# A change to a kernel

A Trainium2 kernel in raw Bass. Each change is traced through the code before it is run; then its result is given, and at the end why.

## The inputs

From the reference program:

~~~python
kernel_name = 'mk_decoder_postln_d1_seqx_r4_ed4d60'
~~~

The reference program's inputs, by name, type and shape:

~~~text
x: float32 [4, 512, 256]
ctx_1024: float32 [4, 512, 256]
L0_attn_Wq: float32 [256, 256]
L0_attn_Wk: float32 [256, 256]
L0_attn_Wv: float32 [256, 256]
L0_attn_Wo: float32 [256, 256]
L0_attn_gamma: float32 [16]
L0_ffn_weight: float32 [256, 256]
L0_ffn_bias: float32 [256]
~~~

## The kernel

This version passes the check below. Parts that the changes do not touch are left out, as marked.

~~~python
import concourse.bass as bass
from concourse import mybir
from contextlib import ExitStack
F32, F32R, BF16, I16 = mybir.dt.float32, mybir.dt.float32r, mybir.dt.bfloat16, mybir.dt.int16
ALU = mybir.AluOpType
ACT = mybir.ActivationFunctionType
AX = mybir.AxisListType
B, S, E, H = 4, 512, 256, 16
D = E // H
P = 128
T = S // P
C = E // P
HC = H // C
SCALE = D ** -0.5
EPS = 1e-5
FP8_MAX = 448.0
Q_PIECE = (0, 0, 0, 1, 1, 2)
K_PIECE = (0, 1, 2, 0, 1, 0)
BLOCKS = len(Q_PIECE)
NORM = BLOCKS * D
ONES = NORM + 6
WAYS = 2
SCORES = 3 * H // WAYS
SLOTS = 8
GROUP = 4
PACK = 1280
KEY_AT = {3: 0, 2: 512, 0: 896, 1: 1024}
CTX_AT = {0: 0, 1: 512, 3: 896, 2: 1024}
TWO_ONES = 1.0 + 0x3F80 * 2.0 ** -23
def past(n):
    return n + 1
def head(n):
    g, q = n // GROUP, n % GROUP
    return HC * (g // 2) + 2 * q + g % 2
def decoder_layer(nc, x, ctx_in, Wq, Wk, Wv, Wo, gamma, weight, bias, out):
    es = ExitStack()
    with es:
        def sb(name, shape, dt=F32):
            return es.enter_context(nc.sbuf_tensor(name, shape, dt))
        def ps(name, shape):
            return es.enter_context(nc.psum_tensor(name, shape, F32))
        def sem(name):
            return es.enter_context(nc.semaphore(name))
        x_rows = x.rearrange("b (t p) e -> p (b t) e", p=P)
        ctx_rows = ctx_in.rearrange("b (t p) e -> p (b t) e", p=P)
        out_rows = out.rearrange("b (t p) e -> p (b t) e", p=P)
        piece_dram = nc.dram_tensor("piece_dram", [B * 2 * C, P, 3, S], BF16).ap()
        norm_dram = nc.dram_tensor("norm_dram", [B * 2, H, 3, S], BF16).ap()
        w_low = {n: sb(n + "_low", [P, C, E], F32R) for n in ("wq", "wk", "wv")}
        wo_sb = sb("wo_sb", [P, C, E])
        ident = sb("ident", [P, P])
# ... lines 52 to 63 left out
        xT_low = sb("xT_low", [P, C, S], F32R)
        w_high = {n: sb(n + "_high", [P, C, E], F32R) for n in ("wq", "wk", "wv")}
        cT = sb("cT", [P, C, S])
        piece = sb("piece", [P, 4, 3, S], BF16)
        rest = sb("rest", [P, 4, S])
        square = sb("square", [P, 4, S])
        n_piece = sb("n_piece", [P, 3, S], BF16)
        n_rest = sb("n_rest", [P, S])
        q_stack = sb("q_stack", [P, H, S], BF16)
        k_stack = sb("k_stack", [P, H, S], BF16)
        v_sb = sb("v_sb", [P, T, H, 2 * D])
        e_sb = sb("e_sb", [P, SLOTS, PACK])
        gram = sb("gram", [P, PACK])
# ... lines 77 to 95 left out
        s_ps = [ps(f"s_ps{i}", [P, 2 * S]) for i in range(WAYS)]
        z_ps = ps("z_ps", [P, S])
        o_ps = ps("o_ps", [P, S])
# ... lines 99 to 107 left out
        piece_st = [sem(f"piece_st{u}") for u in range(4)]
        norm_st = sem("norm_st")
        stack_ld = [sem(f"stack_ld{c}") for c in range(C)]
        norm_ld = [sem(f"norm_ld{c}") for c in range(C)]
        out_st = sem("out_st")
        ones_set = sem("ones_set")
        k_ones_set = sem("k_ones_set")
        const_pool = sem("const_pool")
# ... lines 116 to 121 left out
        cT_mm = sem("cT_mm")
        gram_mm = sem("gram_mm")
        qk_mm = sem("qk_mm")
        exp_free = sem("exp_free")
        wo_mm = sem("wo_mm")
        xat_mm = sem("xat_mm")
        x2T_mm = sem("x2T_mm")
        wT_mm = sem("wT_mm")
        ffn_mm = sem("ffn_mm")
        xT_act = sem("xT_act")
        piece1 = sem("piece1")
        squared = sem("squared")
        piece2 = sem("piece2")
        norm1 = sem("norm1")
        norm2 = sem("norm2")
        exp_done = sem("exp_done")
        oT_act = sem("oT_act")
        cT_act = sem("cT_act")
# ... lines 140 to 145 left out
        w_tops = sem("w_tops")
        w_parts = sem("w_parts")
        rest_dve = sem("rest_dve")
        piece3 = sem("piece3")
        norm_rest = sem("norm_rest")
        norm3 = sem("norm3")
        clamped = sem("clamped")
        cT_dve = sem("cT_dve")
        added = sem("added")
# ... lines 155 to 185 left out
        def _(sp):
# ... lines 187 to 193 left out
            def cell_of(pb, u):
                return bass.ds(4 * pb + 2 * (u % 2) + u // 2, 1)
            def store(pb, u):
                sp.wait_ge(piece2, 4 * pb + u + 1)
                sp.wait_ge(piece3, 4 * pb + u + 1)
                sp.dma_start(piece_dram[cell_of(pb, u)].rearrange("a p i s -> p (a i) s"), piece[:, u]).then_inc(piece_st[u], 16)
            def load(pb, u, first):
                side, c = u % 2, u // 2
                if u == 0:
                    sp.wait_ge(ones_set, 1)
                    sp.wait_ge(k_ones_set, 1)
                if not first:
                    sp.wait_ge(qk_mm, SCORES * (pb - 1) + SCORES // 2 * (c + 1))
                sp.wait_ge(piece_st[u], 16 * (pb + 1))
                stack, pieces = ((q_stack, Q_PIECE), (k_stack, K_PIECE))[side]
                src = piece_dram[cell_of(pb, u)].rearrange("a (h d) i s -> i d (a h) s", d=D)
                for r, i in enumerate(pieces):
                    sp.dma_start(stack[r * D:(r + 1) * D, c * HC:(c + 1) * HC, :], src[i]).then_inc(stack_ld[c], 16)
            def norms_out(pb):
                sp.wait_ge(norm2, pb + 1)
                sp.wait_ge(norm3, pb + 1)
                cell = bass.ds(2 * pb, 2)
                for c in range(C):
                    for side in range(2):
                        at = 64 * c + 32 * side
                        sp.dma_start(norm_dram[cell].rearrange("(w a) h i s -> w h (a i) s", w=2)[side, c * HC:(c + 1) * HC],
                                     n_piece[at:at + HC]).then_inc(norm_st, 16)
            def norms_back(pb, c):
                sp.wait_ge(norm_st, 64 * (pb + 1))
                src = norm_dram[bass.ds(2 * pb, 2)].rearrange("(w a) h i s -> w i (a h) s", w=2)
                for side, stack in enumerate((q_stack, k_stack)):
                    sp.dma_start(stack[NORM + 3 * side:NORM + 3 * side + 3, c * HC:(c + 1) * HC, :],
                                 src[side, :, c * HC:(c + 1) * HC]).then_inc(norm_ld[c], 16)
            def residual(b):
                sp.wait_ge(added, past(4 * b))
                sp.dma_start(x_res[:], x_rows[:, bass.ds(T * b, T), :]).then_inc(x_res_ld, 16)
            def rows_in(n):
                sp.wait_ge(xT_mm, 2 * n + 2)
                sp.dma_start(x_in[:], x_rows[:, bass.ds(T * (n + 1), T), :]).then_inc(x_in_ld, 16)
            def context_in(n):
                sp.wait_ge(cT_mm, 2 * n)
                sp.dma_start(c_in[:], ctx_rows[:, bass.ds(T * n, T), :]).then_inc(c_in_ld, 16)
# ... lines 236 to 266 left out
        def _(pe):
            mm, tr = nc.tensor.matmul, nc.tensor.transpose
            def x_transposed(pb, c, close):
                pe.wait_ge(x_in_ld, 16 * (pb + 1))
                if close:
                    pe.wait_ge(added, past(4 * (pb - 2) + c + 1))
                elif pb == 1:
                    pe.wait_ge(gram_act, 3 - c)
                for t in range(T):
                    last = tr(m_ps[c][:, t * P:(t + 1) * P], x_in[:, t, c * P:(c + 1) * P], ident[:])
                last.then_inc(xT_mm, 1)
            def project(pb, u, bank, close):
                side, c = u % 2, u // 2
                if u == 0:
                    pe.wait_ge(x_parts, 2 * pb + 2)
                elif bank is m_ps[1] and u == 2:
                    if close:
                        pe.wait_ge(added, past(4 * (pb - 2) + 4))
                    else:
                        pe.wait_ge(squared, 4 * pb + 2)
                        pe.wait_ge(rest_dve, 4 * pb + 2)
                elif bank is m_ps[0] and u == 3:
                    if close:
                        pe.wait_ge(x2T_act, past(pb - 1))
                    else:
                        pe.wait_ge(squared, 4 * pb + 1)
                        pe.wait_ge(rest_dve, 4 * pb + 1)
                name = ("wq", "wk")[side]
                n = 0
                for k in range(C):
                    for w, a in ((w_high[name], xT_high), (w_high[name], xT_low), (w_low[name], xT_high)):
                        last = mm(bank[:, 0:S], w[:, k, c * P:(c + 1) * P], a[:, k, :],
                                  start=(n == 0), stop=(n == 3 * C - 1))
                        n += 1
                last.then_inc(proj_mm, 1)
            def norms(pb, close, bank=m_ps[1]):
                pe.wait_ge(squared, 4 * pb + 4)
                pe.wait_ge(rest_dve, 4 * pb + 4)
                if close:
                    pe.wait_ge(x2T_dve, past(pb - 1))
                for c in range(C):
                    for side in range(2):
                        at = 64 * c + 32 * side
                        last = mm(bank[at:at + 32, :], norm_w[:, c, :], square[:, 2 * c + side, :], start=True, stop=True)
                last.then_inc(norm_mm, 1)
            def values(pb, n, first=False):
                if n == 0 and not first:
                    pe.wait_ge(norm_rest, pb + 1)
                    pe.wait_ge(gram_act, 3 * pb)
                for t in (2 * n, 2 * n + 1):
                    i = 0
                    for k in range(C):
                        for a, w in ((xT_high, w_high["wv"]), (xT_high, w_low["wv"]), (xT_low, w_high["wv"])):
                            last = mm(m_ps[n][:, (t % 2) * E:(t % 2 + 1) * E], a[:, k, t * P:(t + 1) * P],
                                      w[:, k, :], start=(i == 0), stop=(i == 3 * C - 1))
                            i += 1
                last.then_inc(v_mm, 1)
            def ctx_transposed(n, c, prep, first=False):
                pe.wait_ge(c_in_ld, 16 * (n + 1))
                if first:
                    pe.wait_ge(v_act, c + 1)
                elif not prep:
                    pe.wait_ge((x2T_act, x2T_dve)[c], past(n))
                elif c == 0:
                    pe.wait_ge(squared, 4 * n + 8)
                    pe.wait_ge(rest_dve, 4 * n + 8)
                else:
                    pe.wait_ge(norm_rest, n + 2)
                for t in range(T):
                    last = tr(m_ps[c][:, t * P:(t + 1) * P], c_in[:, t, c * P:(c + 1) * P], ident[:])
                last.then_inc(cT_mm, 1)
            def context_gram(n, i):
                if i == 0:
                    pe.wait_ge(cT_act, n + 1)
                    pe.wait_ge(cT_dve, n + 1)
                if i == 2:
                    pe.wait_ge(gram_act, 3 * n + 1)
                for j in ((0,), (1, 3), (2,))[i]:
                    w, at = S - P * j, CTX_AT[j] - i * S
                    for k in range(C):
                        last = mm(m_ps[i % 2][:, at:at + w], cT[:, k, j * P:(j + 1) * P],
                                  cT[:, k, j * P:S], start=(k == 0), stop=(k == C - 1))
                last.then_inc(gram_mm, 1)
            def distances(b, p, parts=(0, 1, 2), first=False):
                if p in (0, HC // 2) and 0 in parts:
                    c = p // (HC // 2)
                    pe.wait_ge(norm_ld[c], 32 * (b + 1))
                    pe.wait_ge(stack_ld[c], 32 * BLOCKS * (b + 1))
                for i in parts:
                    if not (first and p == 0):
                        pe.wait_ge(exp_done, SCORES * b + 3 * (p - 1) + i + 1)
                    for h, j in ((i, 3), (i, 2), (i, 0)) if i < 2 else ((0, 1), (1, 1)):
                        w, n = P * (j + 1), head(2 * p + h)
                        dst = s_ps[h][:, KEY_AT[j]:KEY_AT[j] + w] if i < 2 else z_ps[:, h * w:(h + 1) * w]
                        last = mm(dst, k_stack[:, n, j * P:(j + 1) * P], q_stack[:, n, 0:w], start=True, stop=True)
                    last.then_inc(qk_mm, 1)
            def attend(b, g, js=(3, 2, 1, 0)):
                if js[0] == 3:
                    pe.wait_ge(masked, H * b + GROUP * (g + 1))
                    if g == 0:
                        pe.wait_ge(v_act, 2 * b + 2)
                        pe.wait_ge(oT_act, past(2 * b))
                    if g == 2:
                        pe.wait_ge(oT_act, past(2 * b + 1))
                for j in js:
                    w = P * (j + 1)
                    for q in range(GROUP):
                        slot = (GROUP * g + q) % SLOTS
                        last = mm(o_ps[32 * q:32 * q + 32, 0:w], v_sb[:, j, head(GROUP * g + q), :], e_sb[:, slot, KEY_AT[j]:KEY_AT[j] + w],
                                  start=(g % 2 == 0 and j == 3), stop=(g % 2 == 1 and j == 0))
                if js[-1] == 0:
                    last.then_inc(exp_free, 1)
            def project_out(b, p, scores):
                if scores:
                    pe.wait_ge(v_act, 2 * b + 3 + p)
                else:
                    pe.wait_ge(gram_act, 3 * b + 3)
                pe.wait_ge(oT_act, past(2 * b + 2))
                for t in (2 * p, 2 * p + 1):
                    for c in range(C):
                        last = mm(m_ps[p][:, (t % 2) * E:(t % 2 + 1) * E], oT[:, c, t * P:(t + 1) * P],
                                  wo_sb[:, c, :], start=(c == 0), stop=(c == C - 1))
                last.then_inc(wo_mm, 1)
            def attend_context(b, p, prep):
                if p == 0:
                    pe.wait_ge(gram_masked, b + 1)
                if prep:
                    pe.wait_ge(squared, 4 * b + 9 + p)
                    pe.wait_ge(rest_dve, 4 * b + 9 + p)
                for t in (2 * p, 2 * p + 1):
                    pe.wait_ge(normed, 8 * b + t + 1)
                    for j in range(t + 1):
                        at = CTX_AT[j] + P * (t - j)
                        last = mm(m_ps[p][:, (t % 2) * E:(t % 2 + 1) * E], gram[:, at:at + P], x1[:, j, :],
                                  start=(j == 0), stop=(j == t))
                last.then_inc(xat_mm, 1)
            def x2_transposed(b, c, prep):
                if prep and c == 1:
                    pe.wait_ge(squared, 4 * b + 11)
                    pe.wait_ge(rest_dve, 4 * b + 11)
                pe.wait_ge(normed, 8 * b + 8)
                for t in range(T):
                    last = tr(m_ps[c][:, t * P:(t + 1) * P], x2[:, t, c * P:(c + 1) * P], ident[:])
                last.then_inc(x2T_mm, 1)
            def period(n, close, scores, prep):
# ... lines 412 to 416 left out
                if close:
                    project_out(n - 1, 0, scores)
                if scores:
                    distances(n, 2, (0,))
                if close:
                    project_out(n - 1, 1, scores)
                if scores:
                    distances(n, 2, (1, 2))
                    distances(n, 3, (0,))
                    attend(n, 0, (3,))
                if prep:
                    x_transposed(n + 1, 0, True)
                if scores:
                    distances(n, 3, (1,))
                if prep:
                    x_transposed(n + 1, 1, True)
                if scores:
                    attend(n, 0, (2, 1, 0))
                    distances(n, 3, (2,))
                if prep:
                    project(n + 1, 0, m_ps[0], True)
                    project(n + 1, 1, m_ps[1], True)
                if scores:
                    distances(n, 4, (0, 1))
                if close:
                    attend_context(n - 1, 0, prep)
                    attend_context(n - 1, 1, prep)
                if scores:
                    distances(n, 4, (2,))
                    distances(n, 5, (0, 1))
                    attend(n, 1, (3, 2))
                    distances(n, 5, (2,))
                if prep:
                    project(n + 1, 2, m_ps[1], True)
                if scores:
                    attend(n, 1, (1, 0))
                if close:
                    x2_transposed(n - 1, 0, prep)
                if scores:
                    distances(n, 6, (0,))
                if prep:
                    project(n + 1, 3, m_ps[0], True)
                if close:
                    x2_transposed(n - 1, 1, prep)
                if scores:
                    distances(n, 6, (1, 2))
                    distances(n, 7, (0,))
                if prep:
                    norms(n + 1, True)
                if scores:
                    ctx_transposed(n, 0, prep)
                    distances(n, 7, (1, 2))
                    attend(n, 2, (3,))
                    ctx_transposed(n, 1, prep)
                    attend(n, 2, (2, 1, 0))
# ... lines 472 to 499 left out
            last.then_inc(wT_mm, 1)
            project(1, 0, m_ps[0], False)
            project(1, 1, m_ps[1], False)
            distances(0, 0, (0, 1), first=True)
            pe.wait_ge(wT_dve, 1)
            distances(0, 0, (2,), first=True)
            distances(0, 1)
            distances(0, 2, (0, 1))
            project(1, 2, m_ps[1], False)
            distances(0, 2, (2,))
            distances(0, 3, (0,))
            project(1, 3, m_ps[0], False)
            distances(0, 3, (1, 2))
            distances(0, 4, (0,))
            attend(0, 0)
            distances(0, 4, (1,))
            norms(1, False)
            distances(0, 4, (2,))
            distances(0, 5, (0, 1))
            attend(0, 1, (3, 2))
            distances(0, 5, (2,))
            attend(0, 1, (1, 0))
            distances(0, 6)
            distances(0, 7)
            attend(0, 2)
# ... lines 525 to 547 left out
        def _(act):
            act_fn = nc.scalar.activation
            def x_transposed(pb, c):
                act.wait_ge(xT_mm, 2 * pb + c + 1)
                act.wait_ge(v_mm, 2 * pb)
                act_fn(xT_high[:, c, :], m_ps[c][:], ACT.Copy).then_inc(xT_act, 1)
# ... lines 554 to 557 left out
            def w_top(name, loaded, n):
                act.wait_ge(loaded, n)
                act_fn(w_high[name][:], w_raw[name], ACT.Copy).then_inc(w_tops, 1)
            def pieces(pb, u, bank):
                act.wait_ge(proj_mm, 4 * pb + u + 1)
                act.wait_ge(piece_st[u], 16 * pb)
                if u % 2 == 0:
                    act_fn(piece[:, u, 0, :], bank[:, 0:S], ACT.Copy, scale=q_scale[:, u // 2:u // 2 + 1]).then_inc(piece1, 1)
                else:
                    act_fn(piece[:, u, 0, :], bank[:, 0:S], ACT.Copy).then_inc(piece1, 1)
                act.wait_ge(norm_mm, pb)
                act_fn(square[:, u, :], bank[:, 0:S], ACT.Square).then_inc(squared, 1)
            def piece_2(pb, u):
                act.wait_ge(rest_dve, 4 * pb + u + 1)
                act_fn(piece[:, u, 1, :], rest[:, u, :], ACT.Copy).then_inc(piece2, 1)
            def norm_1(pb, bank=m_ps[1]):
                act.wait_ge(norm_mm, pb + 1)
                act.wait_ge(norm_st, 64 * pb)
                act_fn(n_piece[:, 0, :], bank[:], ACT.Copy).then_inc(norm1, 1)
            def norm_2(pb):
                act.wait_ge(norm_rest, pb + 1)
                act_fn(n_piece[:, 1, :], n_rest[:], ACT.Copy).then_inc(norm2, 1)
            def exps(b, p, parts=(0, 1, 2)):
                slot = 2 * p % SLOTS
                for i in parts:
                    act.wait_ge(qk_mm, SCORES * b + 3 * p + i + 1)
                    if p % 2 == 0 and i == 0:
                        act.wait_ge(exp_free, 4 * b + p // 2 + 1)
                    if i < 2:
                        act_fn(e_sb[:, slot + i, 0:2 * S], s_ps[i][:], ACT.Exp).then_inc(exp_done, 1)
                    else:
                        act_fn(e_sb[:, slot:slot + 2, 2 * S:PACK], z_ps[:].rearrange("p (h s) -> p h s", h=2),
                               ACT.Exp).then_inc(exp_done, 1)
            def heads_out(b, c):
                act.wait_ge(exp_free, 4 * b + 2 * c + 4)
                act.wait_ge(wo_mm, past(2 * b))
                act_fn(oT[:, c, :], o_ps[:], ACT.Copy).then_inc(oT_act, 1)
            def ctx_transposed(pb):
                act.wait_ge(cT_mm, 2 * pb + 1)
                act.wait_ge(gram_mm, 3 * pb)
                act_fn(cT[:, 0, :], m_ps[0][:], ACT.Copy).then_inc(cT_act, 1)
            def context_gram(pb, n):
                if n == 0:
                    act.wait_ge(xat_mm, past(2 * pb))
                act.wait_ge(gram_mm, 3 * pb + n + 1)
                a, z = n * S, min(n * S + S, PACK)
                act_fn(gram[:, a:z], m_ps[n % 2][:, 0:z - a], ACT.Copy).then_inc(gram_act, 1)
            def values(pb, n):
                act.wait_ge(exp_free, 4 * pb + 2)
                act.wait_ge(v_mm, 2 * pb + n + 1)
                for t in range(2):
                    dst = v_sb[:, 2 * n + t].rearrange("p (a r) (z d) -> p a r z d", r=2, z=2)
                    s = m_ps[n][:, t * E:(t + 1) * E].rearrange("p (a r d) -> p a r d", r=2, d=D)
                    for r in range(2):
                        last = act_fn(dst[:, :, r, r, :], s[:, :, r, :], ACT.Copy)
                last.then_inc(v_act, 1)
            def x2_transposed(b):
                act.wait_ge(x2T_mm, 2 * b + 1)
                act_fn(x2T[:, 0, bass.ds(S * b, S)], m_ps[0][:], ACT.Copy).then_inc(x2T_act, 1)
            def period(n, close, scores, prep):
# ... lines 618 to 632 left out
                if scores:
                    exps(n, 3, (2,))
                    exps(n, 4)
                if prep:
                    piece_2(n + 1, 0)
                    piece_2(n + 1, 1)
                if scores:
                    exps(n, 5)
                if prep:
# ... lines 642 to 650 left out
                    heads_out(n, 0)
                if prep:
                    norm_1(n + 1)
                    piece_2(n + 1, 2)
                    piece_2(n + 1, 3)
                    norm_2(n + 1)
                if scores:
                    ctx_transposed(n)
                    exps(n, 7)
# ... lines 660 to 669 left out
            pieces(0, 0, first_bank[0])
            pieces(0, 1, first_bank[1])
            pieces(0, 2, first_bank[2])
            piece_2(0, 0)
            piece_2(0, 1)
            pieces(0, 3, first_bank[3])
            act.wait_ge(const_pool, 3)
            values(0, 0)
            values(0, 1)
            piece_2(0, 2)
            ctx_transposed(0)
            piece_2(0, 3)
            norm_1(0, o_ps)
            context_gram(0, 0)
            norm_2(0)
            context_gram(0, 1)
            context_gram(0, 2)
            x_transposed(1, 0)
            x_transposed(1, 1)
            pieces(1, 0, m_ps[0])
            pieces(1, 1, m_ps[1])
            piece_2(1, 0)
            exps(0, 0)
            exps(0, 1)
            exps(0, 2)
            pieces(1, 2, m_ps[1])
            exps(0, 3)
            pieces(1, 3, m_ps[0])
            piece_2(1, 1)
            piece_2(1, 2)
            piece_2(1, 3)
            exps(0, 4, (0, 1))
            norm_1(1)
            exps(0, 4, (2,))
            exps(0, 5, (0, 1))
            norm_2(1)
            exps(0, 5, (2,))
            exps(0, 6)
            exps(0, 7)
# ... lines 709 to 718 left out
            def near(b):
                act_fn(x2_near[:, b], x2T[:, :, b * S:(b + 1) * S], ACT.Copy, scale=fin[:, 2:3]).then_inc(scaled, 1)
            def rows_in_scale(b):
                rows = x2b[:, T * b:T * (b + 1), :]
                act_fn(rows, rows, ACT.Copy, scale=fin[:, 5:6]).then_inc(rows_scaled, 1)
# ... lines 724 to 742 left out
        def _(dve):
            done = [0]
            def link(ins):
                done[0] += 1
                ins.then_inc(step, 1)
                dve.wait_ge(step, done[0])
            def x_split(pb, c):
                dve.wait_ge(xT_act, 2 * pb + c + 1)
                nc.vector.tensor_tensor(xT_low[:, c, :], m_ps[c][:], xT_high[:, c, :].bitcast(F32), ALU.subtract).then_inc(x_parts, 1)
            def w_rest(name, n):
                dve.wait_ge(w_tops, n)
                nc.vector.tensor_tensor(w_low[name][:], w_raw[name], w_high[name][:].bitcast(F32), ALU.subtract).then_inc(w_parts, 1)
            def rests(pb, u, bank):
                dve.wait_ge(piece1, 4 * pb + u + 1)
                dve.wait_ge(piece2, 4 * pb)
                scale = q_scale[:, u // 2:u // 2 + 1] if u % 2 == 0 else 1.0
                dve.wait_ge(squared, 4 * pb + u + 1)
                nc.vector.scalar_tensor_tensor(rest[:, u, :], bank[:, 0:S], scale, piece[:, u, 0, :],
                                               ALU.mult, ALU.subtract).then_inc(rest_dve, 1)
            def piece_3(pb, u):
                dve.wait_ge(piece2, 4 * pb + u + 1)
                nc.vector.tensor_tensor(piece[:, u, 2, :], rest[:, u, :], piece[:, u, 1, :], ALU.subtract).then_inc(piece3, 1)
            def norm_rests(pb, bank=m_ps[1]):
                dve.wait_ge(norm1, pb + 1)
                nc.vector.tensor_tensor(n_rest[:], bank[:], n_piece[:, 0, :], ALU.subtract).then_inc(norm_rest, 1)
            def norm_3(pb):
                dve.wait_ge(norm2, pb + 1)
                nc.vector.tensor_tensor(n_piece[:, 2, :], n_rest[:], n_piece[:, 1, :], ALU.subtract).then_inc(norm3, 1)
            def clamp(b, h):
                dve.wait_ge(exp_done, SCORES * b + 3 * (h // 2) + 3)
                e = e_sb[:, h % SLOTS, :]
                nc.vector.tensor_scalar(e, e, clamp_hi[:, head(h):head(h) + 1], clamp_lo[:, head(h):head(h) + 1],
                                        ALU.min, ALU.max).then_inc(clamped, 1)
            def ctx_transposed(pb):
                dve.wait_ge(cT_mm, 2 * pb + 2)
                dve.wait_ge(gram_mm, 3 * pb)
                nc.vector.tensor_copy(cT[:, 1, :], m_ps[1][:]).then_inc(cT_dve, 1)
# ... lines 780 to 792 left out
            def ln_var(p):
                nc.vector.tensor_scalar(var_eps[:, 2 * p:2 * p + 2], mean_var[:, 2 * p:2 * p + 2, 1], EPS, None,
                                        ALU.add).then_inc(var_ready, 1)
# ... lines 796 to 812 left out
            def ln_out(b, n, p):
                dst = (x1, x2)[n]
                if n == 0:
                    dve.wait_ge(xat_mm, past(2 * b))
                else:
                    dve.wait_ge(biased, past(b))
                dve.wait_ge(rstd_ready, 4 * b + 2 * n + p + 1)
                for t in range(2 * p, 2 * p + 2):
                    nc.vector.tensor_scalar(dst[:, t, :], y[:, t, :], mean_var[:, t, 0:1], rstd[:, t:t + 1],
                                            ALU.subtract, ALU.mult).then_inc(normed, 1)
            def x2_transposed(b):
                dve.wait_ge(x2T_mm, 2 * b + 2)
                nc.vector.tensor_copy(x2T[:, 1, bass.ds(S * b, S)], m_ps[1][:]).then_inc(x2T_dve, 1)
            def largest(b):
                dve.wait_ge(normed, 8 * b + 8)
                nc.vector.tensor_reduce(amax[:, bass.ds(b, 1)], x2[:], AX.XY, ALU.max,
                                        apply_absolute_value=True).then_inc(amax_dve, 1)
            def period(n, close, scores, prep):
# ... lines 831 to 859 left out
                if close:
                    ln_out(n - 1, 1, 0)
                    ln_out(n - 1, 1, 1)
                if prep:
                    piece_3(n + 1, 0)
                    piece_3(n + 1, 1)
                if scores:
                    clamp(n, 9)
                if prep:
# ... lines 869 to 879 left out
                    norm_rests(n + 1)
                if scores:
                    clamp(n, 12)
                if prep:
                    norm_3(n + 1)
                if scores:
                    ctx_transposed(n)
                    clamp(n, 13)
                if prep:
                    piece_3(n + 1, 2)
                if scores:
                    clamp(n, 14)
                    clamp(n, 15)
                if close:
                    largest(n - 1)
                if prep:
                    piece_3(n + 1, 3)
            def quantise(src, scale, near, tmp, t):
                link(nc.vector.tensor_scalar(tmp.bitcast(I16), near.bitcast(I16), 0x7F80, None, ALU.bitwise_and))
                link(nc.vector.tensor_scalar(tmp, tmp, 2.0 ** -6, 1.5 * 2.0 ** 20, ALU.max, ALU.mult))
                for c in range(C):
                    last = nc.vector.scalar_tensor_tensor(t[:, c], src[:, c], scale, tmp[:, c], ALU.mult, ALU.add)
                return last
# ... lines 903 to 914 left out
            def weight_transposed():
                dve.wait_ge(wT_mm, 1)
                nc.vector.tensor_copy(wT.rearrange("p c e -> p (c e)"), z_ps[:]).then_inc(wT_dve, 1)
            def weight_largest():
                dve.wait_ge(ffn_in, 32)
                nc.vector.tensor_reduce(amax[:, B:B + 1], wn, AX.XY, ALU.max, apply_absolute_value=True).then_inc(amax_dve, 1)
# ... lines 921 to 940 left out
            rests(0, 1, first_bank[1])
            rests(0, 2, first_bank[2])
            weight_largest()
            piece_3(0, 0)
            piece_3(0, 1)
            rests(0, 3, first_bank[3])
            ctx_transposed(0)
            piece_3(0, 2)
            norm_rests(0, o_ps)
            norm_3(0)
            piece_3(0, 3)
            x_split(1, 0)
            x_split(1, 1)
            weight_transposed()
# ... lines 955 to 964 left out
            rests(1, 3, m_ps[0])
            clamp(0, 6)
            clamp(0, 7)
            piece_3(1, 0)
            piece_3(1, 1)
            piece_3(1, 2)
            norm_rests(1)
            clamp(0, 8)
            piece_3(1, 3)
            clamp(0, 9)
            clamp(0, 10)
            norm_3(1)
            clamp(0, 11)
            clamp(0, 12)
            clamp(0, 13)
# ... lines 980 to 990 left out
            def quantised(b):
                dve.wait_ge(scaled, b + 1)
                quantise(x2T[:, :, b * S:(b + 1) * S], fin[:, 2:3], x2_near[:, b], magic[:, b], total[:, b]).then_inc(quant_parts, 1)
# ... lines 994 to 1022 left out
            PAIRS = B * T // 2
# ... lines 1024 to 1033 left out
        def _(pool):
# ... lines 1035 to 1097 left out
                            pattern=[[D, 32]], channel_multiplier=-1).then_inc(const_pool, 1)
            g.memset(v_sb[:], 0.0).then_inc(const_pool, 1)
            pool.wait_ge(const_pool, 3)
            g.memset(q_stack[NORM:P].bitcast(F32), TWO_ONES).then_inc(ones_set, 1)
            pool.wait_ge(ones_set, 1)
            g.memset(k_stack[NORM:P].bitcast(F32), 0.0).then_inc(const_pool, 1)
            pool.wait_ge(const_pool, 4)
            g.memset(k_stack[NORM:ONES].bitcast(F32), TWO_ONES).then_inc(k_ones_set, 1)
            pool.wait_ge(k_ones_set, 1)
            g.memset(neg_half[:], -0.5).then_inc(exp_free, 2)
            pool.wait_ge(amax_dve, 1)
            g.partition_all_reduce(fin[:, 1:2], amax[:, B:B + 1], P, bass.bass_isa.ReduceOp.max).then_inc(amax_all, 1)
# ... lines 1110 to 1139 left out
_INS = ["x", "ctx_1024", "L0_attn_Wq", "L0_attn_Wk", "L0_attn_Wv", "L0_attn_Wo", "L0_attn_gamma", "L0_ffn_weight",
        "L0_ffn_bias"]
def kernel(**inputs):
# ... lines 1143 to 1147 left out
    for name in _INS:
        a = _np.ascontiguousarray(inputs[name])
        arrays[f"in_{name}"] = a
        args.append(nc.dram_tensor(f"in_{name}", a.shape, mybir.dt.from_np(a.dtype), kind="ExternalInput").ap())
    out = nc.dram_tensor("out_x", (B, S, E), F32, kind="ExternalOutput").ap()
# ... lines 1153 to 1156 left out
~~~

## The check

Each version is built for the chip and then run in the instruction-level simulator with its race detector on. The run must end, and the outputs must be finite and agree with the reference within bounds. A version can fail by a data race, a semaphore race, a deadlock, NaN or inf, wrong values, a read of memory that it has not written, or a refusal by the build. The simulator fills memory that was never written with NaN and refuses most reads of bytes that still belong to an earlier tile.

## Change 1, to the kernel above

~~~diff
--- before.py
+++ after.py
@@ -14,11 +14,13 @@
 SCALE = D ** -0.5
 EPS = 1e-5
 FP8_MAX = 448.0
-Q_PIECE = (0, 0, 0, 1, 1, 2)
-K_PIECE = (0, 1, 2, 0, 1, 0)
+Q_PIECE = (0, 1, 0)
+K_PIECE = (0, 0, 1)
 BLOCKS = len(Q_PIECE)
 NORM = BLOCKS * D
-ONES = NORM + 6
+ROWS = NORM + 4
+HALF = P // 2
+QUAD = HC // 2
 WAYS = 2
 SCORES = 3 * H // WAYS
 SLOTS = 8
@@ -26,12 +28,16 @@
 PACK = 1280
 KEY_AT = {3: 0, 2: 512, 0: 896, 1: 1024}
 CTX_AT = {0: 0, 1: 512, 3: 896, 2: 1024}
-TWO_ONES = 1.0 + 0x3F80 * 2.0 ** -23
 def past(n):
     return n + 1
+def column(n):
+    return 2 * (n % 2) + n % GROUP // 2
+def stacked(n):
+    g = n // GROUP
+    return QUAD * (g // 2) + 2 * (n % GROUP // 2) + g % 2
 def head(n):
-    g, q = n // GROUP, n % GROUP
-    return HC * (g // 2) + 2 * q + g % 2
+    g = n // GROUP
+    return HC * (g // 2) + 2 * column(n) + g % 2
 def decoder_layer(nc, x, ctx_in, Wq, Wk, Wv, Wo, gamma, weight, bias, out):
     es = ExitStack()
     with es:
@@ -44,8 +50,8 @@
         x_rows = x.rearrange("b (t p) e -> p (b t) e", p=P)
         ctx_rows = ctx_in.rearrange("b (t p) e -> p (b t) e", p=P)
         out_rows = out.rearrange("b (t p) e -> p (b t) e", p=P)
-        piece_dram = nc.dram_tensor("piece_dram", [B * 2 * C, P, 3, S], BF16).ap()
-        norm_dram = nc.dram_tensor("norm_dram", [B * 2, H, 3, S], BF16).ap()
+        piece_dram = nc.dram_tensor("piece_dram", [B * 2 * C, P, 2, S], F32).ap()
+        norm_dram = nc.dram_tensor("norm_dram", [B * 2, H, 2, S], F32).ap()
         w_low = {n: sb(n + "_low", [P, C, E], F32R) for n in ("wq", "wk", "wv")}
         wo_sb = sb("wo_sb", [P, C, E])
         ident = sb("ident", [P, P])
@@ -64,13 +70,11 @@
         xT_low = sb("xT_low", [P, C, S], F32R)
         w_high = {n: sb(n + "_high", [P, C, E], F32R) for n in ("wq", "wk", "wv")}
         cT = sb("cT", [P, C, S])
-        piece = sb("piece", [P, 4, 3, S], BF16)
-        rest = sb("rest", [P, 4, S])
+        piece = sb("piece", [P, 4, 2, S], F32R)
         square = sb("square", [P, 4, S])
-        n_piece = sb("n_piece", [P, 3, S], BF16)
-        n_rest = sb("n_rest", [P, S])
-        q_stack = sb("q_stack", [P, H, S], BF16)
-        k_stack = sb("k_stack", [P, H, S], BF16)
+        n_piece = sb("n_piece", [P, 2, S], F32R)
+        q_stack = sb("q_stack", [P, H // 2, S], F32R)
+        k_stack = sb("k_stack", [P, H // 2, S], F32R)
         v_sb = sb("v_sb", [P, T, H, 2 * D])
         e_sb = sb("e_sb", [P, SLOTS, PACK])
         gram = sb("gram", [P, PACK])
@@ -122,6 +126,7 @@
         cT_mm = sem("cT_mm")
         gram_mm = sem("gram_mm")
         qk_mm = sem("qk_mm")
+        z_half = sem("z_half")
         exp_free = sem("exp_free")
         wo_mm = sem("wo_mm")
         xat_mm = sem("xat_mm")
@@ -131,9 +136,7 @@
         xT_act = sem("xT_act")
         piece1 = sem("piece1")
         squared = sem("squared")
-        piece2 = sem("piece2")
         norm1 = sem("norm1")
-        norm2 = sem("norm2")
         exp_done = sem("exp_done")
         oT_act = sem("oT_act")
         cT_act = sem("cT_act")
@@ -146,9 +149,7 @@
         w_tops = sem("w_tops")
         w_parts = sem("w_parts")
         rest_dve = sem("rest_dve")
-        piece3 = sem("piece3")
         norm_rest = sem("norm_rest")
-        norm3 = sem("norm3")
         clamped = sem("clamped")
         cT_dve = sem("cT_dve")
         added = sem("added")
@@ -194,9 +195,10 @@
             def cell_of(pb, u):
                 return bass.ds(4 * pb + 2 * (u % 2) + u // 2, 1)
             def store(pb, u):
-                sp.wait_ge(piece2, 4 * pb + u + 1)
-                sp.wait_ge(piece3, 4 * pb + u + 1)
-                sp.dma_start(piece_dram[cell_of(pb, u)].rearrange("a p i s -> p (a i) s"), piece[:, u]).then_inc(piece_st[u], 16)
+                sp.wait_ge(piece1, 4 * pb + u + 1)
+                sp.wait_ge(rest_dve, 4 * pb + u + 1)
+                sp.dma_start(piece_dram[cell_of(pb, u)].rearrange("a p i s -> p (a i) s"),
+                             piece[:, u].bitcast(F32)).then_inc(piece_st[u], 16)
             def load(pb, u, first):
                 side, c = u % 2, u // 2
                 if u == 0:
@@ -206,24 +208,27 @@
                     sp.wait_ge(qk_mm, SCORES * (pb - 1) + SCORES // 2 * (c + 1))
                 sp.wait_ge(piece_st[u], 16 * (pb + 1))
                 stack, pieces = ((q_stack, Q_PIECE), (k_stack, K_PIECE))[side]
-                src = piece_dram[cell_of(pb, u)].rearrange("a (h d) i s -> i d (a h) s", d=D)
+                src = piece_dram[cell_of(pb, u)].rearrange("a (z h d) i s -> z i d (a h) s", z=2, d=D)
                 for r, i in enumerate(pieces):
-                    sp.dma_start(stack[r * D:(r + 1) * D, c * HC:(c + 1) * HC, :], src[i]).then_inc(stack_ld[c], 16)
+                    for z in range(2):
+                        at = HALF * z + r * D
+                        sp.dma_start(stack[at:at + D, c * QUAD:(c + 1) * QUAD, :].bitcast(F32), src[z, i]).then_inc(stack_ld[c], 16)
             def norms_out(pb):
-                sp.wait_ge(norm2, pb + 1)
-                sp.wait_ge(norm3, pb + 1)
+                sp.wait_ge(norm1, pb + 1)
+                sp.wait_ge(norm_rest, pb + 1)
                 cell = bass.ds(2 * pb, 2)
                 for c in range(C):
                     for side in range(2):
                         at = 64 * c + 32 * side
                         sp.dma_start(norm_dram[cell].rearrange("(w a) h i s -> w h (a i) s", w=2)[side, c * HC:(c + 1) * HC],
-                                     n_piece[at:at + HC]).then_inc(norm_st, 16)
+                                     n_piece[at:at + HC].bitcast(F32)).then_inc(norm_st, 16)
             def norms_back(pb, c):
                 sp.wait_ge(norm_st, 64 * (pb + 1))
-                src = norm_dram[bass.ds(2 * pb, 2)].rearrange("(w a) h i s -> w i (a h) s", w=2)
+                src = norm_dram[bass.ds(2 * pb, 2)].rearrange("(w a) (c z h) i s -> w c z i (a h) s", w=2, c=C, z=2)
                 for side, stack in enumerate((q_stack, k_stack)):
-                    sp.dma_start(stack[NORM + 3 * side:NORM + 3 * side + 3, c * HC:(c + 1) * HC, :],
-                                 src[side, :, c * HC:(c + 1) * HC]).then_inc(norm_ld[c], 16)
+                    for z in range(2):
+                        at = HALF * z + NORM + 2 * side
+                        sp.dma_start(stack[at:at + 2, c * QUAD:(c + 1) * QUAD, :].bitcast(F32), src[side, c, z]).then_inc(norm_ld[c], 16)
             def residual(b):
                 sp.wait_ge(added, past(4 * b))
                 sp.dma_start(x_res[:], x_rows[:, bass.ds(T * b, T), :]).then_inc(x_res_ld, 16)
@@ -347,19 +352,24 @@
                         last = mm(m_ps[i % 2][:, at:at + w], cT[:, k, j * P:(j + 1) * P],
                                   cT[:, k, j * P:S], start=(k == 0), stop=(k == C - 1))
                 last.then_inc(gram_mm, 1)
-            def distances(b, p, parts=(0, 1, 2), first=False):
-                if p in (0, HC // 2) and 0 in parts:
+            def distances(b, p, first=False):
+                if p in (0, HC // 2):
                     c = p // (HC // 2)
-                    pe.wait_ge(norm_ld[c], 32 * (b + 1))
-                    pe.wait_ge(stack_ld[c], 32 * BLOCKS * (b + 1))
-                for i in parts:
-                    if not (first and p == 0):
-                        pe.wait_ge(exp_done, SCORES * b + 3 * (p - 1) + i + 1)
-                    for h, j in ((i, 3), (i, 2), (i, 0)) if i < 2 else ((0, 1), (1, 1)):
-                        w, n = P * (j + 1), head(2 * p + h)
-                        dst = s_ps[h][:, KEY_AT[j]:KEY_AT[j] + w] if i < 2 else z_ps[:, h * w:(h + 1) * w]
-                        last = mm(dst, k_stack[:, n, j * P:(j + 1) * P], q_stack[:, n, 0:w], start=True, stop=True)
-                    last.then_inc(qk_mm, 1)
+                    pe.wait_ge(norm_ld[c], 64 * (b + 1))
+                    pe.wait_ge(stack_ld[c], 64 * BLOCKS * (b + 1))
+                if not (first and p == 0):
+                    pe.wait_ge(exp_done, SCORES * b + 3 * p)
+                for h, j in ((1, 1), (0, 3), (1, 3), (0, 2), (1, 2), (0, 0), (1, 0), (0, 1)):
+                    w, n = P * (j + 1), stacked(2 * p + h)
+                    dst = z_ps[:, h * w:(h + 1) * w] if j == 1 else s_ps[h][:, KEY_AT[j]:KEY_AT[j] + w]
+                    rows = slice(HALF * h, HALF * h + ROWS)
+                    if (h, j) == (0, 1):
+                        pe.wait_ge(z_half, HC * b + p + 1)
+                    m = mm(dst, k_stack[rows, n, j * P:(j + 1) * P], q_stack[rows, n, 0:w], start=True, stop=True)
+                    if (h, j) == (1, 1):
+                        m.then_inc(z_half, 1)
+                    if (h, j) in ((0, 0), (1, 0), (0, 1)):
+                        m.then_inc(qk_mm, 1)
             def attend(b, g, js=(3, 2, 1, 0)):
                 if js[0] == 3:
                     pe.wait_ge(masked, H * b + GROUP * (g + 1))
@@ -370,9 +380,9 @@
                         pe.wait_ge(oT_act, past(2 * b + 1))
                 for j in js:
                     w = P * (j + 1)
-                    for q in range(GROUP):
-                        slot = (GROUP * g + q) % SLOTS
-                        last = mm(o_ps[32 * q:32 * q + 32, 0:w], v_sb[:, j, head(GROUP * g + q), :], e_sb[:, slot, KEY_AT[j]:KEY_AT[j] + w],
+                    for n in range(GROUP * g, GROUP * g + GROUP):
+                        slot, q = n % SLOTS, column(n)
+                        last = mm(o_ps[32 * q:32 * q + 32, 0:w], v_sb[:, j, head(n), :], e_sb[:, slot, KEY_AT[j]:KEY_AT[j] + w],
                                   start=(g % 2 == 0 and j == 3), stop=(g % 2 == 1 and j == 0))
                 if js[-1] == 0:
                     last.then_inc(exp_free, 1)
@@ -417,35 +427,28 @@
                 if close:
                     project_out(n - 1, 0, scores)
                 if scores:
-                    distances(n, 2, (0,))
+                    distances(n, 2)
                 if close:
                     project_out(n - 1, 1, scores)
                 if scores:
-                    distances(n, 2, (1, 2))
-                    distances(n, 3, (0,))
+                    distances(n, 3)
                     attend(n, 0, (3,))
                 if prep:
                     x_transposed(n + 1, 0, True)
-                if scores:
-                    distances(n, 3, (1,))
-                if prep:
                     x_transposed(n + 1, 1, True)
                 if scores:
                     attend(n, 0, (2, 1, 0))
-                    distances(n, 3, (2,))
                 if prep:
                     project(n + 1, 0, m_ps[0], True)
                     project(n + 1, 1, m_ps[1], True)
                 if scores:
-                    distances(n, 4, (0, 1))
+                    distances(n, 4)
                 if close:
                     attend_context(n - 1, 0, prep)
                     attend_context(n - 1, 1, prep)
                 if scores:
-                    distances(n, 4, (2,))
-                    distances(n, 5, (0, 1))
+                    distances(n, 5)
                     attend(n, 1, (3, 2))
-                    distances(n, 5, (2,))
                 if prep:
                     project(n + 1, 2, m_ps[1], True)
                 if scores:
@@ -453,19 +456,17 @@
                 if close:
                     x2_transposed(n - 1, 0, prep)
                 if scores:
-                    distances(n, 6, (0,))
+                    distances(n, 6)
                 if prep:
                     project(n + 1, 3, m_ps[0], True)
                 if close:
                     x2_transposed(n - 1, 1, prep)
                 if scores:
-                    distances(n, 6, (1, 2))
-                    distances(n, 7, (0,))
+                    distances(n, 7)
                 if prep:
                     norms(n + 1, True)
                 if scores:
                     ctx_transposed(n, 0, prep)
-                    distances(n, 7, (1, 2))
                     attend(n, 2, (3,))
                     ctx_transposed(n, 1, prep)
                     attend(n, 2, (2, 1, 0))
@@ -500,25 +501,18 @@
             last.then_inc(wT_mm, 1)
             project(1, 0, m_ps[0], False)
             project(1, 1, m_ps[1], False)
-            distances(0, 0, (0, 1), first=True)
             pe.wait_ge(wT_dve, 1)
-            distances(0, 0, (2,), first=True)
+            distances(0, 0, first=True)
             distances(0, 1)
-            distances(0, 2, (0, 1))
+            distances(0, 2)
             project(1, 2, m_ps[1], False)
-            distances(0, 2, (2,))
-            distances(0, 3, (0,))
+            distances(0, 3)
             project(1, 3, m_ps[0], False)
-            distances(0, 3, (1, 2))
-            distances(0, 4, (0,))
             attend(0, 0)
-            distances(0, 4, (1,))
+            distances(0, 4)
             norms(1, False)
-            distances(0, 4, (2,))
-            distances(0, 5, (0, 1))
-            attend(0, 1, (3, 2))
-            distances(0, 5, (2,))
-            attend(0, 1, (1, 0))
+            distances(0, 5)
+            attend(0, 1)
             distances(0, 6)
             distances(0, 7)
             attend(0, 2)
@@ -567,16 +561,10 @@
                     act_fn(piece[:, u, 0, :], bank[:, 0:S], ACT.Copy).then_inc(piece1, 1)
                 act.wait_ge(norm_mm, pb)
                 act_fn(square[:, u, :], bank[:, 0:S], ACT.Square).then_inc(squared, 1)
-            def piece_2(pb, u):
-                act.wait_ge(rest_dve, 4 * pb + u + 1)
-                act_fn(piece[:, u, 1, :], rest[:, u, :], ACT.Copy).then_inc(piece2, 1)
             def norm_1(pb, bank=m_ps[1]):
                 act.wait_ge(norm_mm, pb + 1)
                 act.wait_ge(norm_st, 64 * pb)
                 act_fn(n_piece[:, 0, :], bank[:], ACT.Copy).then_inc(norm1, 1)
-            def norm_2(pb):
-                act.wait_ge(norm_rest, pb + 1)
-                act_fn(n_piece[:, 1, :], n_rest[:], ACT.Copy).then_inc(norm2, 1)
             def exps(b, p, parts=(0, 1, 2)):
                 slot = 2 * p % SLOTS
                 for i in parts:
@@ -633,9 +621,6 @@
                 if scores:
                     exps(n, 3, (2,))
                     exps(n, 4)
-                if prep:
-                    piece_2(n + 1, 0)
-                    piece_2(n + 1, 1)
                 if scores:
                     exps(n, 5)
                 if prep:
@@ -651,9 +636,6 @@
                     heads_out(n, 0)
                 if prep:
                     norm_1(n + 1)
-                    piece_2(n + 1, 2)
-                    piece_2(n + 1, 3)
-                    norm_2(n + 1)
                 if scores:
                     ctx_transposed(n)
                     exps(n, 7)
@@ -670,39 +652,29 @@
             pieces(0, 0, first_bank[0])
             pieces(0, 1, first_bank[1])
             pieces(0, 2, first_bank[2])
-            piece_2(0, 0)
-            piece_2(0, 1)
             pieces(0, 3, first_bank[3])
             act.wait_ge(const_pool, 3)
             values(0, 0)
             values(0, 1)
-            piece_2(0, 2)
             ctx_transposed(0)
-            piece_2(0, 3)
             norm_1(0, o_ps)
             context_gram(0, 0)
-            norm_2(0)
             context_gram(0, 1)
             context_gram(0, 2)
             x_transposed(1, 0)
             x_transposed(1, 1)
             pieces(1, 0, m_ps[0])
             pieces(1, 1, m_ps[1])
-            piece_2(1, 0)
             exps(0, 0)
             exps(0, 1)
             exps(0, 2)
             pieces(1, 2, m_ps[1])
             exps(0, 3)
             pieces(1, 3, m_ps[0])
-            piece_2(1, 1)
-            piece_2(1, 2)
-            piece_2(1, 3)
             exps(0, 4, (0, 1))
             norm_1(1)
             exps(0, 4, (2,))
             exps(0, 5, (0, 1))
-            norm_2(1)
             exps(0, 5, (2,))
             exps(0, 6)
             exps(0, 7)
@@ -754,20 +726,13 @@
                 nc.vector.tensor_tensor(w_low[name][:], w_raw[name], w_high[name][:].bitcast(F32), ALU.subtract).then_inc(w_parts, 1)
             def rests(pb, u, bank):
                 dve.wait_ge(piece1, 4 * pb + u + 1)
-                dve.wait_ge(piece2, 4 * pb)
                 scale = q_scale[:, u // 2:u // 2 + 1] if u % 2 == 0 else 1.0
                 dve.wait_ge(squared, 4 * pb + u + 1)
-                nc.vector.scalar_tensor_tensor(rest[:, u, :], bank[:, 0:S], scale, piece[:, u, 0, :],
+                nc.vector.scalar_tensor_tensor(piece[:, u, 1, :], bank[:, 0:S], scale, piece[:, u, 0, :].bitcast(F32),
                                                ALU.mult, ALU.subtract).then_inc(rest_dve, 1)
-            def piece_3(pb, u):
-                dve.wait_ge(piece2, 4 * pb + u + 1)
-                nc.vector.tensor_tensor(piece[:, u, 2, :], rest[:, u, :], piece[:, u, 1, :], ALU.subtract).then_inc(piece3, 1)
             def norm_rests(pb, bank=m_ps[1]):
                 dve.wait_ge(norm1, pb + 1)
-                nc.vector.tensor_tensor(n_rest[:], bank[:], n_piece[:, 0, :], ALU.subtract).then_inc(norm_rest, 1)
-            def norm_3(pb):
-                dve.wait_ge(norm2, pb + 1)
-                nc.vector.tensor_tensor(n_piece[:, 2, :], n_rest[:], n_piece[:, 1, :], ALU.subtract).then_inc(norm3, 1)
+                nc.vector.tensor_tensor(n_piece[:, 1, :], bank[:], n_piece[:, 0, :].bitcast(F32), ALU.subtract).then_inc(norm_rest, 1)
             def clamp(b, h):
                 dve.wait_ge(exp_done, SCORES * b + 3 * (h // 2) + 3)
                 e = e_sb[:, h % SLOTS, :]
@@ -860,9 +825,6 @@
                 if close:
                     ln_out(n - 1, 1, 0)
                     ln_out(n - 1, 1, 1)
-                if prep:
-                    piece_3(n + 1, 0)
-                    piece_3(n + 1, 1)
                 if scores:
                     clamp(n, 9)
                 if prep:
@@ -880,20 +842,14 @@
                     norm_rests(n + 1)
                 if scores:
                     clamp(n, 12)
-                if prep:
-                    norm_3(n + 1)
                 if scores:
                     ctx_transposed(n)
                     clamp(n, 13)
-                if prep:
-                    piece_3(n + 1, 2)
                 if scores:
                     clamp(n, 14)
                     clamp(n, 15)
                 if close:
                     largest(n - 1)
-                if prep:
-                    piece_3(n + 1, 3)
             def quantise(src, scale, near, tmp, t):
                 link(nc.vector.tensor_scalar(tmp.bitcast(I16), near.bitcast(I16), 0x7F80, None, ALU.bitwise_and))
                 link(nc.vector.tensor_scalar(tmp, tmp, 2.0 ** -6, 1.5 * 2.0 ** 20, ALU.max, ALU.mult))
@@ -941,14 +897,9 @@
             rests(0, 1, first_bank[1])
             rests(0, 2, first_bank[2])
             weight_largest()
-            piece_3(0, 0)
-            piece_3(0, 1)
             rests(0, 3, first_bank[3])
             ctx_transposed(0)
-            piece_3(0, 2)
             norm_rests(0, o_ps)
-            norm_3(0)
-            piece_3(0, 3)
             x_split(1, 0)
             x_split(1, 1)
             weight_transposed()
@@ -965,15 +916,10 @@
             rests(1, 3, m_ps[0])
             clamp(0, 6)
             clamp(0, 7)
-            piece_3(1, 0)
-            piece_3(1, 1)
-            piece_3(1, 2)
             norm_rests(1)
             clamp(0, 8)
-            piece_3(1, 3)
             clamp(0, 9)
             clamp(0, 10)
-            norm_3(1)
             clamp(0, 11)
             clamp(0, 12)
             clamp(0, 13)
@@ -1098,12 +1044,8 @@
                             pattern=[[D, 32]], channel_multiplier=-1).then_inc(const_pool, 1)
             g.memset(v_sb[:], 0.0).then_inc(const_pool, 1)
             pool.wait_ge(const_pool, 3)
-            g.memset(q_stack[NORM:P].bitcast(F32), TWO_ONES).then_inc(ones_set, 1)
-            pool.wait_ge(ones_set, 1)
-            g.memset(k_stack[NORM:P].bitcast(F32), 0.0).then_inc(const_pool, 1)
-            pool.wait_ge(const_pool, 4)
-            g.memset(k_stack[NORM:ONES].bitcast(F32), TWO_ONES).then_inc(k_ones_set, 1)
-            pool.wait_ge(k_ones_set, 1)
+            g.memset(q_stack[:].bitcast(F32), 1.0).then_inc(ones_set, 1)
+            g.memset(k_stack[:].bitcast(F32), 1.0).then_inc(k_ones_set, 1)
             g.memset(neg_half[:], -0.5).then_inc(exp_free, 2)
             pool.wait_ge(amax_dve, 1)
             g.partition_all_reduce(fin[:, 1:2], amax[:, B:B + 1], P, bass.bass_isa.ReduceOp.max).then_inc(amax_all, 1)
~~~

### Trace

1. The diff in order.
- Constants: `Q_PIECE = (0, 1, 0)`, `K_PIECE = (0, 0, 1)`, so BLOCKS=3, NORM=48, ROWS=52, HALF=64, QUAD=4. `column` and `stacked` are new; `head` is altered.
- `piece_dram`, `norm_dram`, `piece`, `n_piece`, `q_stack` and `k_stack` become two-piece 4-byte tensors. `rest` and `n_rest` go.
- Semaphore `z_half` is new. `piece2`, `piece3`, `norm2` and `norm3` go.
- SP: `store`, `load`, `norms_out` and `norms_back` get new waits and half-partition copies.
- PE: `distances` uses rows 0..51 and 64..115, with no parts. `attend` uses `column(n)`. Call order changes in `period` and the prologue.
- ACT/DVE: the second and third piece functions go. `rests` and `norm_rests` write piece 1.
- Pool: two whole-stack memsets of 1.0 replace three partial ones.

2. Space. `piece` goes 12288 to 16384 bytes per partition, `n_piece` 3072 to 4096; `rest` (8192) and `n_rest` (2048) disappear. Each stack stays 16384 (8·512·4 against 16·512·2). The total shrinks by 5120 bytes.

3. Do heads and stack cells agree? For n=0..3, `column` gives 0,2,1,3 and `head` gives 0,4,2,6. For n=4..7, `head` gives 1,5,3,7. `stacked` gives 0,0,2,2 and then 1,1,3,3. The load view `(z h d)` puts head 4z+h in half z, cell h. Head 4 is half 1, cell 0: `distances` with p=0, h=1 reads rows 64..115 of cell 0. Head 6 is half 1, cell 2, read by n=3. Head 7 is half 1, cell 3, read by n=7. The last, n=15, has `head` 15 and `stacked` 7, also consistent.

4. Does `attend` put each head where `oT` expects it? The output starts at 32·column(n), and `v_sb` holds odd heads in the upper 16 columns. Head 4 goes to partition 64; head 5 (n=5, column 2) to 64+16=80. That is 16·head. The exp slots are n%8 on both sides, and `clamp` uses the same `head(h)`. The start flags are at j=3 on even g, one quadrant each, covering w=512; reordering the quadrants disturbs nothing.

5. Norm rows. `norms_back` writes q norms to rows 48,49 (+64z) and k norms to rows 50,51. The other stack holds 1.0 there from the memset. The products are therefore qn0+qn1+kn0+kn1. `(c z h)` splits 16 heads as 2·2·4, and `src[side, c, z]` is [2, 4, S], matching the destination. Piece blocks multiply high·high, low·high and high·low, the same three products that `project` keeps.

6. DMA counts. Per c, two u values, three pieces and two halves make 12 DMAs, 192 increments: `64 * BLOCKS * (b + 1)` at b=0 is 192. Norms: two sides and two halves make 64, matching `64 * (b + 1)`. `norm_st` still gets four DMAs, 64. Every element of rows 0..51 and 64..115 is written before `distances`, and the matmuls read no further rows.

7. Can a memset now run over loaded data? It covers rows 0..127, not only the tail. `load` waits `ones_set` and `k_ones_set` at u == 0, on the one SP stream. The calls of `load` are in left out lines, so which u comes first is not shown. The u == 0 guard is unaltered and a load with u == 0 leading is what the guard supposes; nothing printed contradicts it. The two memsets touch different tensors, so they need no wait between them.

8. Are piece buffers reused safely without `piece2`? ACT waits `piece_st[u] >= 16*pb` before writing piece 0. DVE waits `piece1 >= 4*pb+u+1` before writing piece 1, so the earlier store is complete through ACT. `store` waits both `piece1` and `rest_dve`. For norms, ACT waits `norm_st >= 64*pb`, DVE waits `norm1`, and `norms_out` waits `norm_rest`. All are ordered.

9. Row tiles and PSUM banks. The Trainium skill's tiling part on TensorE and its PSUM page say that matmuls in different row groups overlap, and that two row tiles writing one bank × quadrant collide. Half 0 writes the two banks of `s_ps[0]`, half 1 the two of `s_ps[1]`. The shared bank is `z_ps`: (1,1) first, (0,1) last. The last one waits `z_half >= HC*b+p+1`. At b=0, p=0 it is 1, p=7 it is 8; b=1, p=0 it is 9; b=3, p=7 it is 32. One increment per pair, attached to the (1,1) matmul, so it signals completion. The next pair's (1,1) waits `exp_done >= 24*b+3*p`, and the third exp had waited for `qk_mm` from (0,1). At p=0 of batch 0, the bank's earlier tenant is released by `wT_dve`. No collision.

10. Can ACT read scores early? `qk_mm` increments at (0,0), (1,0), (0,1). The skill's TensorE page states that matmuls complete in program order across tiles. Value 1 covers (0,3),(0,2),(0,0); value 2 covers the half-1 blocks; value 3 covers z, with (1,1) covered by `z_half`. Three per pair, 24 per batch as SCORES. SP's wait for 12 is the end of p=3, the last reader of cells 0..3.

11. Deadlock in the prologue. `distances(0, 1)` needs exp_done 3, given after pieces(1,0) and (1,1), whose projects precede. `distances(0, 3)` needs 9, exps(0,2), before pieces(1,2) on ACT. `distances(0, 4)` needs 12; exps(0,3) comes after pieces(1,2), whose project is already issued. attend(0,0) needs only pairs 0 and 1, and raises `exp_free` from 2 to 3 for exps(0,4). norms(1) stands before `distances(0, 5)`, which needs 15; ACT has norm_1(1) between the parts of exps 4, so this order is needed and held. attend(0,1) raises `exp_free` to 4 for exps(0,6). No cycle.

12. Deadlock in `period`. `distances(n, 4)` needs exps(n,3,(2,)), whose ACT predecessors can need project(n+1,0) and (n+1,1), both before it. `distances(n, 6)` needs all of exps(n,5), which precedes the hidden pieces part. `distances(n, 7)` needs all of exps(n,6); of the exps calls only exps(n,7) follows norm_1(n+1) among the printed lines, so exps 6 is before it and norms(n+1) after `distances(n, 7)` is safe. For `distances(n, 2)` and `(n, 3)` ACT's first lines are left out; exps(n,3,(2,)) as the first printed one leaves pairs 1 and 2 earlier, and no cycle is shown.

13. Operands. Starts 0 and 64 with 52 rows fit 64-row tiles; both operands share a start. DMAs use F32 views on both sides, so no cast is asked of SP. DVE reads F32 views and writes F32R, as `x_split` does. Whether the builder minds an F32R operand filled by DMA or memset through a view, the Trainium skill does not say.

14. Weighing. No fault was found. The riskiest access is the two row tiles into `z_ps`, closed by `pe.wait_ge(z_half, HC * b + p + 1)`. Residual doubt lies in hidden ACT order and F32R producer rules. The forecast is a pass.

Verdict before the run: it passes the check (chance of passing: 77 in 100).

### Result

The version passed the check. It also gave the right result on a Trainium2 chip.

## Why change 1 passed

A near version failed with a data race:

~~~text
PsumBankConflict: PSUM bank conflict (core 0): PE WRITE(z_ps) and the earlier PE WRITE(z_ps) both use PSUM bank 4, partitions 0-31, and nothing orders them: the earlier instruction is PE instruction #101 and engine PE is only synchronized with PE instructions through #88. PSUM collision: two Tensor Engine matmuls from different row tiles (stationary operands at SBUF partitions 64 and 0, tiling mode 64x128) write the same PSUM bank quadrant (partitions 0-127 and 0-127) without ordering. The PE array runs different row tiles of one tiling mode concurrently; on trn2 this is NRT error 1004 (PSUM_COLLISION) at 4 or more fp32 columns per matmul and silently wrong sums at 1-2 columns.
[cut]
~~~

From that version to this one:

~~~diff
--- before.py
+++ after.py
@@ -127,4 +127,5 @@
         gram_mm = sem("gram_mm")
         qk_mm = sem("qk_mm")
+        z_half = sem("z_half")
         exp_free = sem("exp_free")
         wo_mm = sem("wo_mm")
@@ -363,5 +364,9 @@
                     dst = z_ps[:, h * w:(h + 1) * w] if j == 1 else s_ps[h][:, KEY_AT[j]:KEY_AT[j] + w]
                     rows = slice(HALF * h, HALF * h + ROWS)
+                    if (h, j) == (0, 1):
+                        pe.wait_ge(z_half, HC * b + p + 1)
                     m = mm(dst, k_stack[rows, n, j * P:(j + 1) * P], q_stack[rows, n, 0:w], start=True, stop=True)
+                    if (h, j) == (1, 1):
+                        m.then_inc(z_half, 1)
                     if (h, j) in ((0, 0), (1, 0), (0, 1)):
                         m.then_inc(qk_mm, 1)
~~~

The place most easily broken is `z_ps`. Each pair's `(1, 1)` block reads rows 64 to 115 of the stacks and its `(0, 1)` block rows 0 to 51, so two row tiles write one bank across all four quadrants. Program order does not order those writes. The Trainium skill's PSUM page says so and puts the ordering on software, and the message says the same.

The near version lacked `z_half`. Its checker reported two PE writes to `z_ps` from stationary partitions 64 and 0 in tiling mode 64x128, with PE synchronized only through #88 while the earlier write was #101. The pair is likely a `(1, 1)` block and the `(0, 1)` block after it, since only those lines differ.

Here `m.then_inc(z_half, 1)` sits on the `(1, 1)` matmul, and `pe.wait_ge(z_half, HC * b + p + 1)` stands before `(0, 1)`. The count runs from 1 to 32, one per pair.

In the other direction, the next pair's `(1, 1)` follows `pe.wait_ge(exp_done, SCORES * b + 3 * p)`, whose last exp read `z_ps` after `(0, 1)` raised `qk_mm`. The score tensors need no such wait, because `s_ps[0]` and `s_ps[1]` each serve one half.

The kernel before the change used one full-height stack from partition 0 for every block, so these matmuls had no second row tile.

The trace in hindsight. The forecast was right. Step 9 decided it: it named the shared bank, the two row tiles, the `z_half` values 1, 8, 9 and 32, and the return order through `exp_done`. The result settles, for the fills of this kernel, step 13's doubt about F32R operands filled through F32 views, by DMA from `piece_dram` and `norm_dram` and by memset, and step 7's about the order of loads after the whole-stack memsets. Step 7 rested on left-out calls of `load`, and step 12 on left-out ACT lines in `period`, where the places of `exps(n, 6)` and of the pieces for n+1 were inferred. Step 11's use of `attend(0, 0)` also relies on left-out masking lines.

To carry over. When a change splits a matmul's contraction rows into two row tiles, list each PSUM bank quadrant that both tiles write, and check that the earlier matmul's completion is waited for, directly or through another engine's semaphore, or that an explicit drain stands, before the later one, in both directions. PE program order does not supply that order.
